# A change to a kernel

A Trainium2 kernel in raw Bass. Each change is traced through the code before it is run; then its result is given, and at the end why.

## The inputs

From the reference program:

~~~python
kernel_name = 'mk_recurrent_d2_jaxref_r8_5fe01c'
~~~

The reference program's inputs, by name, type and shape:

~~~text
L0_attn_x: float32 [32, 256, 128]
L0_attn_time_decay: float32 [128, 1]
L0_attn_time_first: float32 [128, 1]
L0_attn_time_mix: float32 [1, 1, 128]
L0_attn_Wk: float32 [128, 128]
L0_attn_Wv: float32 [128, 128]
L0_attn_Wr: float32 [128, 128]
L0_attn_Wo: float32 [128, 128]
L0_ffn_k0: bool [256, 512]
L0_ffn_k1: bool [512, 512]
L0_ffn_k2: bool [512, 128]
L0_ffn_s0: float32 []
L0_ffn_s1: float32 []
L0_ffn_s2: float32 []
L1_attn_W_in: float32 [128, 512]
L1_attn_conv_w: float32 [256, 1, 4]
L1_attn_conv_b: float32 [256]
L1_attn_W_x: float32 [256, 288]
L1_attn_W_dt: float32 [16, 256]
L1_attn_b_dt: float32 [256]
L1_attn_W_out: float32 [256, 128]
L1_ffn_shared_up: float32 [2, 64, 128]
L1_ffn_shared_down: float32 [2, 128, 64]
L1_ffn_routed_up: float32 [16, 64, 128]
L1_ffn_routed_down: float32 [16, 128, 64]
L1_ffn_router_w: float32 [16, 128]
~~~

## The kernel

This version passes the check below. Parts that the changes do not touch are left out, as marked.

~~~python
from contextlib import ExitStack
import math
import concourse.bass as bass
from concourse import mybir
ALU = mybir.AluOpType
ACT = mybir.ActivationFunctionType
AX = mybir.AxisListType
F32 = mybir.dt.float32
F16 = mybir.dt.float16
BF16 = mybir.dt.bfloat16
U8 = mybir.dt.uint8
P = 128
EPS = 1e-5
ARENA = 25 * 1024
WK_EPS = 1e-9
K_CAP = 60.0
SP_CAP = 30.0
XS = 2.0 ** 11
W0S = 2.0 ** -4
W1S = 2.0 ** -9
FS = 4.0 * 2.0 ** 2
ZS = 2.0 ** -21
SEM_NAMES = """
# ... lines 24 to 33 left out
def build(nc, A, out):
    B, T, C = A["L0_attn_x"].shape
    SEQ = 512 // T
    N = SEQ * T
    J = N // P
    G = B * T // N
    F = A["L0_ffn_k0"].shape[1]
    FC = F // P
    POOLED = 2
    DI = A["L1_attn_W_in"].shape[1] // 2
    IC = DI // P
    DS = A["L1_attn_W_dt"].shape[0]
    TAPS = A["L1_attn_conv_w"].shape[2]
    NR, E, _ = A["L1_ffn_routed_up"].shape
    NS = A["L1_ffn_shared_up"].shape[0]
    TOP_K = 4
    UC = (NS + NR) * E // P
    RC = NR * E // P
    assert G % 2 == 0
    GP = 3
    GV = RC - GP
    I_IN, I_UP, I_RW, I_WX, I_DT, I_CW, I_CB = range(7)
    NSC = 7
    XC_S, C_FAC, B_FAC, D_FAC = range(4)
    x_d = A["L0_attn_x"].rearrange("b t c -> (b t) c").rearrange("(g p j) c -> g p (j c)", p=P, j=J)
    out_d = out.rearrange("b t c -> (b t) c").rearrange("(g p j) c -> g p (j c)", p=P, j=J)
    with ExitStack() as ctx:
        def sb(name, shape, dt=F32):
            return ctx.enter_context(nc.sbuf_tensor(name, shape, dt))
        sem = {n: ctx.enter_context(nc.semaphore(n)) for n in SEM_NAMES}
        bank = [ctx.enter_context(nc.psum_tensor(f"bank{i}", [P, 512], F32)) for i in range(8)]
# ... lines 65 to 97 left out
        upH = sb("upH", [P, UC * P], F16)
        upL = sb("upL", [P, UC * P], F16)
        rwH = sb("rwH", [P, NR], F16)
        rwL = sb("rwL", [P, NR], F16)
        w_inH = sb("w_inH", [P, 2 * DI], F16)
        w_inL = sb("w_inL", [P, 2 * DI], F16)
        amax = sb("amax", [P, NSC])
        pow2 = sb("pow2", [P, NSC])
        wsc = sb("wsc", [P, NSC])
        inv = sb("inv", [P, NSC])
        xinv = sb("xinv", [P, 3])
        bnd = sb("bnd", [P, 2])
        fac = sb("fac", [P, 4])
        cws = sb("cws", [P, IC, TAPS])
        dnT = sb("dnT", [P, UC * P])
        wcH = sb("wcH", [P, IC, DI], F16)
        wcL = sb("wcL", [P, IC, DI], F16)
        wbs = sb("wbs", [P, IC])
        s1 = sb("s1", [P, IC, DS + 1])
        s1W = sb("s1W", [P, IC, P], F16)
        s2W = sb("s2W", [P, DI], F16)
        s2B = sb("s2B", [P, P], F16)
        st = sb("st", [P, J, 6])
        mv = sb("mv", [P, J, 2])
        ve = sb("ve", [P, J])
        rstd = sb("rstd", [P, J])
        xn = sb("xn", [P, J, P])
        xh = sb("xh", [P, N], F16)
        xl = sb("xl", [P, N], F16)
        thf = sb("thf", [P, N])
        gp = sb("gp", [P, N])
        sg = sb("sg", [P, N])
        prev = sb("prev", [P, SEQ, T])
        Pk = sb("Pk", [P, SEQ, T + 1])
        Pv = sb("Pv", [P, SEQ, T + 1])
        pe_ = sb("pe_", [P, J, NR + TOP_K])
        arena = sb("arena", [P, ARENA])
        used = {0: 0, 1: 0}
        def tile(layer, shape, dt=F32):
            size = math.prod(shape[1:]) * (2 if dt in (F16, BF16) else 4) // 4
            flat = arena[0:shape[0], used[layer]:used[layer] + size]
            used[layer] += size
            flat = flat if dt == F32 else flat.bitcast(dt)
            names = "abcd"[:len(shape) - 1]
            if len(names) == 1:
                return flat
            return flat.rearrange(f"p ({' '.join(names)}) -> p {' '.join(names)}", **dict(zip(names, shape[1:])))
        xm = tile(0, [P, N])
        ek = tile(0, [P, N])
# ... lines 147 to 182 left out
        H = tile(1, [P, IC, N])
# ... lines 184 to 211 left out
        WQ_ALL, WA_ALL, WK_ALL, WB_ALL = (16 * len(w) for w in (loads_q, loads_a, loads_k, loads_b))
# ... lines 213 to 218 left out
        UB, NB = len(up_b), len(up_b) + len(dn_b)
        assert len(up_b[-1]) == 2 and len(dn_b[-1]) == 1
        b_T, b_K, b_V, b_RX, b_Z0, b_Z1, b_S, b_F = bank
        q_T, q_Q, _, _, _, _, q_S, q_F = bank
        q_D = (bank[2], bank[3])
        q_U = (bank[4], bank[5])
        b_Z = ((b_K, b_V, b_Z0, b_Z1), (b_Z0, b_Z1, b_Z0, b_Z1))
        block = ctx.enter_context(nc.Block())
        def after(eng, semaphore, value):
            if not (isinstance(value, int) and value <= 0):
                eng.wait_ge(semaphore, value)
        def has(n):
            return not isinstance(n, int) or 0 <= n < G
        def at_most(n):
            return min(n, G) if isinstance(n, int) else n
        def bodies(eng, body, between={}):
            def peeled(n):
                body(n)
                if n in between:
                    between[n]()
            for n in range(3):
                peeled(n)
            with eng.Fori(3, G - 1) as n:
                body(n)
            for n in range(G - 1, G + 2):
                peeled(n)
        def paired(eng, body):
            for n in range(3):
                body(n, n % 2)
            with eng.Fori(0, (G - 4) // 2) as i:
                body(2 * i + 3, 1)
                body(2 * i + 4, 0)
            for n in range(G - 1, G + 2):
                body(n, n % 2)
        TAP_ORDER = ((0, 0), (0, 1), (1, 0), (0, 2), (1, 1), (1, 2))
        CONV_AT = {kt: i + 1 for i, kt in enumerate(TAP_ORDER)}
        CONV_DONE = [CONV_AT[k, TAPS - 2] for k in range(IC)]
        def xs_of(n):
            return x_all[:, bass.ds(n * N, N)]
        def seqs(ap):
            return ap.rearrange("p (s t) -> p s t", s=SEQ)
        @block.sync
        def _(sp):
            sp.dma_start(xs_of(0), x_d[0]).then_inc(sem["x_loaded"], 16)
            for dst, src in loads_q:
                sp.dma_start(dst, src).then_inc(sem["wq_loaded"], 16)
            sp.wait_ge(sem["x_loaded"], 16)
            sp.dma_start(xs_of(1), x_d[1]).then_inc(sem["x_loaded"], 16)
            sp.wait_ge(sem["rank_clear"], 2)
            for dst, src in loads_b:
                sp.dma_start(dst, src, allow_slow_non_contiguous=dst.shape[1] == IC).then_inc(sem["wb_loaded"], 16)
            with sp.Fori(2, G) as n:
                sp.wait_ge(sem["x_loaded"], n * 16)
                sp.dma_start(xs_of(n), x_d[bass.ds(n, 1)].rearrange("g p f -> (g p) f")).then_inc(sem["x_loaded"], 16)
            def store(n):
                sp.wait_ge(sem["b_out"], n + 1)
                dst = out_d[n] if isinstance(n, int) else out_d[bass.ds(n, 1)].rearrange("g p f -> (g p) f")
                sp.dma_start(dst, xs_of(n)).then_inc(sem["stored"], 16)
            for n in range(3):
                store(n)
            with sp.Fori(3, G) as n:
                store(n)
            sp.wait_ge(sem["stored"], 16 * G)
        @block.gpsimd
        def _(pool):
# ... lines 284 to 293 left out
            def normalise_step(n, ph, step):
# ... lines 295 to 299 left out
                elif step == 1:
                    after(pool, sem[ph + "xnT"], n)
                    g.tensor_tensor(xn[:, :, :], xs_of(n).rearrange("p (j c) -> p j c", j=J),
                                    mv[:, :, 0:1].to_broadcast([P, J, P]), ALU.subtract).then_inc(sem[ph + "centred"], 1)
                else:
                    pool.wait_ge(sem[ph + "rstd"], n + 1)
# ... lines 306 to 308 left out
            def normalise(n, ph):
                for step in range(3):
                    normalise_step(n, ph, step)
# ... lines 312 to 325 left out
            def layer0(n):
                f, m = n, n - 1
                if has(m):
                    for j in range(POOLED):
                        pool.wait_ge(sem["a_hi1"], FC * m + j + 1)
                        g.tensor_tensor(hl[:, 1, j, :], relu[:, j, :], hh[:, 1, j, :], ALU.subtract).then_inc(sem["a_low"], 1)
                    pool.wait_ge(sem["a_rec"], m + 1)
                    pool.wait_ge(sem["a_ysr"], m + 1)
# ... lines 334 to 347 left out
            def spread_of_rows(n):
                pool.wait_ge(sem["b_stat"], n + 1)
                g.tensor_tensor(ve[:, :], mv[:, :, 1], epsc[:, :], ALU.add).then_inc(sem["b_vareps"], 1)
                pool.wait_ge(sem["b_vareps"], n + 1)
                g.tensor_tensor(rstd[:, :], ve[:, :], neghalf[:, :], ALU.pow).then_inc(sem["b_rstd"], 1)
            def constants():
                pool.wait_ge(sem["absmax_ready"], NSC)
                g.partition_all_reduce(amax[:, :], amax[:, :], P, bass.bass_isa.ReduceOp.max).then_inc(sem["absmax_all"], 1)
            bodies(pool, layer0, {1: constants, G - 1: lambda: spread_of_rows(0)})
            def spread_gates(n):
                wide = [P, J, NR, P // NR]
                pool.wait_ge(sem["b_gt"], n + 1)
                pool.wait_ge(sem["b_rs"], n + 1)
                after(pool, sem["b_gtT"], n)
                g.tensor_tensor(gx[:, :, :, :], gt[:, :, :].unsqueeze(3).to_broadcast(wide),
                                rs[:, :].unsqueeze(2).unsqueeze(3).to_broadcast(wide), ALU.mult).then_inc(sem["b_gx"], 1)
            def layer1(n):
                f, m = n, n - 1
                if has(m):
                    for c in range(GV, RC):
                        pool.wait_ge(sem["b_act"], UC * m + c + 2)
                        after(pool, sem["b_down"], UC * m)
                        pool.wait_ge(sem["b_gate"], m + 1)
                        g.tensor_tensor(prod[:, c, :], act[:, c + 1, :], gate[:, :], ALU.mult).then_inc(sem["b_actp"], 1)
                if has(f) and has(f + 1):
                    spread_of_rows(f + 1)
                if has(f):
                    spread_gates(f)
                if has(m):
                    for k in range(IC):
                        pool.wait_ge(sem["b_cr"], IC * m + k + 1)
                        pool.wait_ge(sem["b_scan"], IC * m + k + 1)
                        after(pool, sem["b_s"], m)
                        g.tensor_tensor(yb[:, k, :], H[:, k, :], cr[:, k, :], ALU.mult).then_inc(sem["b_y"], 1)
            bodies(pool, layer1)
        @block.scalar
        def _(actv):
# ... lines 385 to 390 left out
            actv.wait_ge(sem["chan_ready"], 1)
            a.activation(tch[:, 1:2], tch[:, 0:1], ACT.Exp, scale=-1.0).then_inc(sem["chan_ready"], 1)
            a.activation(tch[:, 2:3], chan[:, 1:2], ACT.Exp).then_inc(sem["chan_ready"], 1)
            actv.wait_ge(sem["mix_ready"], 1)
            def high(layer, n, j):
                actv.wait_ge(sem[("a_z0", "a_z1")[layer]], FC * n + j + 1)
                if layer:
                    after(actv, sem["a_f"], n)
                src = b_Z[layer][j][:, :]
                if layer and j < POOLED:
                    after(actv, sem["a_low"], POOLED * n)
                    a.activation(relu[:, j, :], src, ACT.Relu).then_inc(sem["a_relu"], 1)
                    actv.wait_ge(sem["a_relu"], POOLED * n + j + 1)
                    src = relu[:, j, :]
                a.activation(hh[:, layer, j, :], src, ACT.Relu).then_inc(sem[("a_hi0", "a_hi1")[layer]], 1)
            def layer0(n):
                f, m = n, n - 1
                if has(f):
                    actv.wait_ge(sem["a_xnT"], f + 1)
                    after(actv, sem["a_xm"], f)
                    a.activation(prev[:, :, 1:T], seqs(b_T[:, :])[:, :, 0:T - 1], ACT.Copy,
                                 scale=tch[:, 3:4]).then_inc(sem["a_prev"], 1)
                    after(actv, sem["a_z0"], FC * f)
                    a.activation(xh[:, :], b_T[:, :], ACT.Copy, scale=XS).then_inc(sem["a_xh"], 1)
                if has(m):
                    high(1, m, 0)
# ... lines 417 to 423 left out
                if has(f):
                    actv.wait_ge(sem["a_ekm"], f + 1)
                    after(actv, sem["a_wk"], f)
                    a.activation(wkc[:, :], ekm[:, :], ACT.Copy, scale=tch[:, 2:3], bias=WK_EPS).then_inc(sem["a_wkc"], 1)
                if has(m):
                    high(1, m, 3)
                if has(f):
                    actv.wait_ge(sem["a_kv"], f + 1)
                    after(actv, sem["a_wkv"], f)
                    a.activation(kvc[:, :], kv[:, :], ACT.Copy, scale=tch[:, 2:3]).then_inc(sem["a_kvc"], 1)
                    actv.wait_ge(sem["a_r"], f + 1)
                    a.activation(thr[:, :], b_RX[:, :], ACT.Tanh, scale=0.5).then_inc(sem["a_thr"], 1)
                    high(0, f, 0)
                    actv.wait_ge(sem["a_thr"], f + 1)
                    after(actv, sem["a_ysr"], f)
                    a.activation(sr[:, :], thr[:, :], ACT.Copy, scale=0.5, bias=0.5).then_inc(sem["a_sr"], 1)
                    high(0, f, 1)
                    high(0, f, 2)
                    high(0, f, 3)
                if has(m):
                    actv.wait_ge(sem["a_f"], m + 1)
                    after(actv, sem["a_gp"], m)
                    if isinstance(m, int) and m == 0:
                        actv.wait_ge(sem["const_done"], 1)
                    a.activation(thf[:, :], b_F[:, :], ACT.Tanh, scale=c3[:, 2:3]).then_inc(sem["a_thf"], 1)
            def weights():
                turned_high(0)
                actv.wait_ge(sem["scales_ready"], 1)
                for i in range(UB):
                    actv.wait_ge(sem["prep_turned"], i + 1)
                    w = min(UC * P - 4 * i * P, 4 * P)
                    last = a.activation(upH[:, 4 * i * P:4 * i * P + w], (b_K, b_V)[i % 2][:, 0:w], ACT.Copy,
                                        scale=wsc[:, I_UP:I_UP + 1])
                    if i == UB - 1:
                        last = a.activation(rwH[:, :], (b_K, b_V)[i % 2][:, w:w + NR], ACT.Copy, scale=wsc[:, I_RW:I_RW + 1])
                    last.then_inc(sem["prep_high"], 1)
            def turned_high(n):
                actv.wait_ge(sem["b_xnT"], n + 1)
                after(actv, sem["b_up"], UC * n)
                a.activation(xh[:, :], q_T[:, :], ACT.Copy, scale=XS).then_inc(sem["b_xh"], 1)
            bodies(actv, layer0, {G: weights})
            GELU_SET, EXP_SET, SILU_SET = "gelu_and_others", "natural_log_exp_and_others", "silu_and_others"
            def layer1(n, par):
                f, m, t = n, n - 1, n - 2
                def gates_out():
                    actv.wait_ge(sem["b_gtT"], m + 1)
                    after(actv, sem["b_actg"], GV * m)
                    after(actv, sem["b_actp"], GP * m)
                    a.activation(gate[:, :], q_Q[:, :], ACT.Copy).then_inc(sem["b_gate"], 1)
                def ffn_silu():
                    actv.wait_ge(sem["b_down"], UC * (t + 1))
                    after(actv, sem["b_sg"], t)
                    a.activation(gp[:, :], q_F[:, :], ACT.Silu).then_inc(sem["b_g"], 1)
                def conv_input(k):
                    actv.wait_ge(sem["b_xin"], IC * f + k + 1)
                    after(actv, sem["b_conv"], IC * f * (TAPS - 1))
                    after(actv, sem["b_xc"], IC * f)
                    a.activation(u[:, k, :], q_U[k][:, :], ACT.Identity, scale=cws[:, k, TAPS - 1:TAPS],
                                 bias=cb[:, k:k + 1]).then_inc(sem["b_u0"], 1)
                def res_silu(k):
                    actv.wait_ge(sem["b_res"], IC * f + k + 1)
                    if has(t):
                        actv.wait_ge(sem["b_cr"], IC * t + k + 1)
                    a.activation(r[:, par, k, :], (q_T, q_S)[k][:, :], ACT.Silu,
                                 scale=xinv[:, I_IN:I_IN + 1]).then_inc(sem["b_r"], 1)
                def high_z():
                    actv.wait_ge(sem["b_z"], m + 1)
                    after(actv, sem["b_b"], m)
                    a.activation(z[:, :], q_D[0][:, :], ACT.Copy, scale=ZS).then_inc(sem["b_zh"], 1)
                def step_size(k):
                    actv.wait_ge(sem["b_d"], IC * m + k + 1)
                    after(actv, sem["b_delta"], IC * m)
                    a.activation(xdt[:, k, :], q_D[1 - k][:, :], ACT.Identity, scale=fac[:, D_FAC:D_FAC + 1],
                                 bias=bdt[:, k:k + 1]).then_inc(sem["b_xdt"], 1)
                def conv_silu(k):
                    actv.wait_ge(sem["b_conv"], IC * f * (TAPS - 1) + CONV_DONE[k])
                    if has(t):
                        actv.wait_ge(sem["b_bx"], IC * t + IC)
                    a.activation(xc[:, par, k, :], u[:, k, :], ACT.Silu).then_inc(sem["b_xc"], 1)
                def exponential(k):
                    actv.wait_ge(sem["b_xdt"], IC * m + k + 1)
                    a.activation(e_[:, k, :], xdt[:, k, :], ACT.Exp).then_inc(sem["b_e"], 1)
                def logarithm(k):
                    actv.wait_ge(sem["b_em"], IC * m + k + 1)
                    a.activation(e_[:, k, :], e_[:, k, :], ACT.Ln, bias=1.0).then_inc(sem["b_ln"], 1)
                def high_xc(k):
                    actv.wait_ge(sem["b_xc"], IC * f + k + 1)
                    after(actv, sem["b_c"], IC * f)
                    a.activation(xch[:, k, :], xc[:, par, k, :], ACT.Copy, scale=fac[:, XC_S:XC_S + 1]).then_inc(sem["b_xch"], 1)
                def gelu(c):
                    actv.wait_ge(sem["b_up"], UC * f + c + 1)
                    if has(m):
                        if c > GV:
                            actv.wait_ge(sem["b_actp"], GP * m + c - GV)
                        elif c:
                            actv.wait_ge(sem["b_actg"], GV * m + c)
                        else:
                            actv.wait_ge(sem["b_down"], UC * m + 1)
                    a.activation(act[:, c, :], q_U[c % 2][:, :], ACT.Gelu, scale=xinv[:, I_UP:I_UP + 1]).then_inc(sem["b_act"], 1)
                if has(m):
                    gates_out()
                if has(t):
                    ffn_silu()
                if has(f):
                    conv_input(0)
                    conv_input(1)
                if has(m):
                    high_z()
                    step_size(0)
                if has(f):
                    res_silu(0)
                if has(m):
                    step_size(1)
                if has(f):
                    res_silu(1)
                    conv_silu(0)
                    conv_silu(1)
                a.preload_act_table_set(EXP_SET)
                if has(m):
                    exponential(0)
                    exponential(1)
                if has(f):
                    actv.wait_ge(sem["b_lg"], f + 1)
                    after(actv, sem["b_gt"], f)
                    a.activation(pe_[:, :, 0:NR], lg[:, :, :], ACT.Exp, scale=xinv[:, I_RW:I_RW + 1]).then_inc(sem["b_pe"], 1)
                    high_xc(0)
                if has(m):
                    logarithm(0)
                    logarithm(1)
                a.preload_act_table_set(GELU_SET)
                if has(f):
                    gelu(0)
                    gelu(1)
                    high_xc(1)
                    for c in range(2, UC):
                        gelu(c)
                if has(f) and has(f + 1):
                    turned_high(f + 1)
                a.preload_act_table_set(SILU_SET)
            a.preload_act_table_set(SILU_SET)
            paired(actv, layer1)
        @block.vector
        def _(dve):
            v = nc.vector
            steps = [0]
            def link(ins):
                steps[0] += 1
                ins.then_inc(sem["chain"], 1)
                dve.wait_ge(sem["chain"], steps[0])
            def row_stats(n):
                for j in range(J):
                    last = v.bn_stats(st[:, j, :], x_all[:, bass.ds(n * N + j * P, P)])
                last.then_inc(sem["bn_done"], 1)
            def row_moments(ready):
                for j in range(J):
                    last = v.bn_aggr(mv[:, j, :], st[:, j, :])
                last.then_inc(ready, 1)
# ... lines 581 to 584 left out
            def links(*instructions):
                for ins in instructions:
                    steps[0] += 1
                    ins.then_inc(sem["chain"], 1)
                dve.wait_ge(sem["chain"], steps[0])
# ... lines 590 to 608 left out
            def low(layer, n, j):
                dve.wait_ge(sem[("a_hi0", "a_hi1")[layer]], FC * n + j + 1)
                v.scalar_tensor_tensor(hl[:, layer, j, :], b_Z[layer][j][:, :], 0.0, hh[:, layer, j, :],
                                       ALU.max, ALU.subtract).then_inc(sem[("a_lo0", "a_lo1")[layer]], 1)
            def layer0(n):
                f, m, t = n, n - 1, n - 2
                ahead = has(f) and has(f + 1)
                if has(f):
# ... lines 617 to 625 left out
                    after(dve, sem["a_z0"], FC * f)
                    v.scalar_tensor_tensor(xl[:, :], b_T[:, :], XS, xh[:, :], ALU.mult, ALU.subtract).then_inc(sem["a_xl"], 1)
                    if ahead:
                        row_moments(sem["a_stat"])
# ... lines 630 to 674 left out
            def magnitudes():
                flat = "p a b -> p (a b)"
                dve.wait_ge(sem["wb_loaded"], WB_ALL)
                dve.wait_ge(sem["const_ready"], 9)
                for i, w in ((I_IN, w_in[:, :]), (I_UP, up_n[:, :, :].rearrange(flat)), (I_RW, rw_n[:, :]),
                             (I_WX, wx[:, :, :].rearrange(flat)), (I_DT, wdt[:, :]),
                             (I_CW, cw[:, :, :].rearrange(flat)), (I_CB, cb[:, :])):
                    v.tensor_reduce(amax[0:w.shape[0], i:i + 1], w, AX.X, ALU.max,
                                    apply_absolute_value=True).then_inc(sem["absmax_ready"], 1)
            def col(t, i):
                return t[:, i:i + 1]
# ... lines 686 to 688 left out
                def pow2_of(dst, src):
                    return v.tensor_scalar(dst.bitcast(mybir.dt.int32), src.bitcast(mybir.dt.int32), 0x7F800000,
                                           None, ALU.bitwise_and)
# ... lines 692 to 708 left out
            def matrices():
# ... lines 710 to 716 left out
                def halves(high, low, src, factor):
                    link(v.tensor_scalar(high, src, factor, None, ALU.mult))
                    return v.scalar_tensor_tensor(low, src, factor, high, ALU.mult, ALU.subtract)
# ... lines 720 to 728 left out
                v.scalar_tensor_tensor(s1W[:, :, 96:96 + DS + 1], s1[:, :, :], col(wsc, I_WX), s1W[:, :, 96:96 + DS + 1],
                                       ALU.mult, ALU.subtract)
                v.scalar_tensor_tensor(s2W[64:96, :], wdt[64:96, :], wsc[64:96, I_DT:I_DT + 1], s2W[64:96, :],
                                       ALU.mult, ALU.subtract)
                for r in (0, 32, 96):
                    last = v.memset(s2B[r:r + 1, :], 1.0)
                last.then_inc(sem["prep_sbuf"], 1)
            def turned_matrices():
                flat = "p a b -> p (a b)"
                turned_low(0)
                for i in range(NB):
                    ps = (b_K, b_V)[i % 2]
                    b = i if i < UB else i - UB
                    w = min(UC * P - 4 * b * P, 4 * P)
                    part = slice(4 * b * P, 4 * b * P + w)
                    if i < UB:
                        dve.wait_ge(sem["prep_high"], i + 1)
                        last = v.scalar_tensor_tensor(upL[:, part], ps[:, 0:w], col(wsc, I_UP), upH[:, part],
                                                      ALU.mult, ALU.subtract)
                    else:
                        dve.wait_ge(sem["prep_turned"], i + 1)
                        last = v.tensor_copy(dnT[:, part], ps[:, 0:w])
                    if i == UB - 1:
                        last = v.scalar_tensor_tensor(rwL[:, :], ps[:, w:w + NR], col(wsc, I_RW), rwH[:, :],
                                                      ALU.mult, ALU.subtract)
                    last.then_inc(sem["prep_out"], 1)
            def turned_low(n):
                dve.wait_ge(sem["b_xh"], n + 1)
                after(dve, sem["b_up"], UC * n)
                v.scalar_tensor_tensor(xl[:, :], q_T[:, :], XS, xh[:, :], ALU.mult, ALU.subtract).then_inc(sem["b_xl"], 1)
            def normalised(n):
                dve.wait_ge(sem["b_rstd"], n + 1)
                after(dve, sem["b_xnT"], n)
                for j in range(J):
                    last = v.tensor_scalar(xn[:, j, :], x_all[:, bass.ds(n * N + j * P, P)], mv[:, j, 0:1],
                                           rstd[:, j:j + 1], ALU.subtract, ALU.mult)
                last.then_inc(sem["b_xn"], 1)
            bodies(dve, layer0, {0: magnitudes, 2: scales, G - 1: matrices, G: turned_matrices})
            def top_four(n):
                dve.wait_ge(sem["b_pe"], n + 1)
                v.reduce_sum(sm[:, :], pe_[:, :, 0:NR], AX.X).then_inc(sem["b_sum"], 1)
                for j in range(J):
# ... lines 771 to 780 left out
            def gates(n):
                dve.wait_ge(sem["b_rep"], n + 1)
                v.tensor_tensor(gt[:, :, :], pe_[:, :, 0:NR], rep[:, :, 0:NR], ALU.subtract).then_inc(sem["b_gt"], 1)
            def conv(n, k, t):
                if t == 0:
                    dve.wait_ge(sem["b_u0"], IC * n + k + 1)
                else:
                    dve.wait_ge(sem["b_conv"], IC * n * (TAPS - 1) + CONV_AT[k, t - 1])
                back = TAPS - 1 - t
                uk = seqs(u[:, k, :])[:, :, back:]
                v.scalar_tensor_tensor(uk, seqs(q_U[k][:, :])[:, :, 0:T - back], cws[:, k, t:t + 1], uk, ALU.mult, ALU.add)\
                    .then_inc(sem["b_conv"], 1)
            def layer1(n, par):
                f, m, t = n, n - 1, n - 2
                ahead = has(f) and has(f + 1)
                def gated(c):
                    dve.wait_ge(sem["b_act"], UC * m + c + 2)
                    after(dve, sem["b_down"], UC * m)
                    dve.wait_ge(sem["b_gate"], m + 1)
                    v.tensor_tensor(prod[:, c, :], act[:, c + 1, :], gate[:, :],
                                    ALU.mult).then_inc(sem["b_actg"], 1)
                def low_z():
                    dve.wait_ge(sem["b_zh"], m + 1)
                    v.scalar_tensor_tensor(z[32:64, :], q_D[0][32:64, :], ZS, z[32:64, :], ALU.mult,
                                           ALU.subtract).then_inc(sem["b_zl"], 1)
                def cap(k):
                    dve.wait_ge(sem["b_e"], IC * m + k + 1)
                    v.tensor_scalar(e_[:, k, :], e_[:, k, :], math.exp(SP_CAP), None, ALU.min).then_inc(sem["b_em"], 1)
                def softplus(k):
                    dve.wait_ge(sem["b_ln"], IC * m + k + 1)
                    v.tensor_tensor(delta[:, k, :], xdt[:, k, :], e_[:, k, :], ALU.max).then_inc(sem["b_delta"], 1)
                def output_weight(k):
                    dve.wait_ge(sem["b_c"], IC * m + k + 1)
                    dve.wait_ge(sem["b_r"], IC * m + k + 1)
                    after(dve, sem["b_y"], IC * m)
                    v.scalar_tensor_tensor(cr[:, k, :], q_D[1 - k][:, :], fac[:, C_FAC:C_FAC + 1], r[:, 1 - par, k, :],
                                           ALU.mult, ALU.mult).then_inc(sem["b_cr"], 1)
                def low_xc(k):
                    dve.wait_ge(sem["b_xch"], IC * f + k + 1)
                    v.scalar_tensor_tensor(xcl[:, k, :], xc[:, par, k, :], fac[:, XC_S:XC_S + 1], xch[:, k, :],
                                           ALU.mult, ALU.subtract).then_inc(sem["b_xcl"], 1)
                def scan_input(k):
                    v.scalar_tensor_tensor(bx[:, k, :], q_T[:, :], fac[:, B_FAC:B_FAC + 1], xc[:, 1 - par, k, :],
                                           ALU.mult, ALU.mult).then_inc(sem["b_bx"], 1)
                def state(k):
                    dve.wait_ge(sem["b_bx"], IC * m + k + 1)
                    dve.wait_ge(sem["b_delta"], IC * m + k + 1)
                    after(dve, sem["b_y"], IC * m)
                    for s in range(SEQ):
                        w = slice(s * T, (s + 1) * T)
                        last = v.tensor_tensor_scan(H[:, k, w], delta[:, k, w], bx[:, k, w], 0.0, ALU.mult, ALU.add)
                    last.then_inc(sem["b_scan"], 1)
                if ahead:
                    if isinstance(f, int) and f == G - 2:
                        dve.wait_ge(sem["a_x1"], G)
                    row_stats(f + 1)
                if has(t):
                    dve.wait_ge(sem["b_g"], t + 1)
                    dve.wait_ge(sem["b_s"], t + 1)
                    after(dve, sem["b_sgT"], t)
                    v.tensor_tensor(sg[:, :], q_S[:, :], gp[:, :], ALU.mult).then_inc(sem["b_sg"], 1)
                if has(f):
                    lp = q_Q[:, 0:J * NR].rearrange("p (j r) -> p j r", r=NR)
                    if ahead:
                        dve.wait_ge(sem["bn_done"], G + f + 2)
                    dve.wait_ge(sem["b_rout"], f + 1)
                    v.tensor_reduce(mx[:, :], lp, AX.X, ALU.max).then_inc(sem["b_mx"], 1)
                if ahead:
                    row_moments(sem["b_stat"])
                if has(f):
                    dve.wait_ge(sem["b_mx"], f + 1)
                    after(dve, sem["b_pe"], f)
                    v.tensor_tensor(lg[:, :, :], lp, mx[:, :].unsqueeze(2).to_broadcast([P, J, NR]),
                                    ALU.subtract).then_inc(sem["b_lg"], 1)
                if has(m):
                    gated(0)
                if has(f):
                    for k, tap in TAP_ORDER[:3]:
                        conv(f, k, tap)
                if has(m):
                    low_z()
                if has(f):
                    for k, tap in TAP_ORDER[3:]:
                        conv(f, k, tap)
                if ahead:
                    normalised(f + 1)
                if has(m):
                    gated(1)
                    gated(2)
                    output_weight(0)
                    gated(3)
                    cap(0)
                    cap(1)
# ... lines 874 to 881 left out
                    gated(4)
                    dve.wait_ge(sem["b_b"], m + 1)
                    scan_input(0)
                    scan_input(1)
                    softplus(0)
                    softplus(1)
                    state(0)
                    state(1)
                if has(f):
                    low_xc(0)
                    low_xc(1)
                if ahead:
                    turned_low(f + 1)
            paired(dve, layer1)
        @block.tensor
        def _(pe):
            def mm(ps, lhsT, rhs, start=True, stop=True):
                return nc.tensor.matmul(ps, lhsT, rhs, start=start, stop=stop)
            def split3(ps, wh, wl, h, l):
                mm(ps, wh, h, True, False)
                mm(ps, wh, l, False, False)
                return mm(ps, wl, h, False, True)
            def turn_rows(ps):
                for j in range(J):
                    last = nc.tensor.transpose(ps[:, j::J], xn[:, j, :], ident[:, :])
                return last
            def turn_back(ps):
                for j in range(J):
                    last = nc.tensor.transpose(ps[:, j * P:(j + 1) * P], sg[:, j::J], ident[:, :])
                return last
            pe.wait_ge(sem["wq_loaded"], WQ_ALL)
            pe.wait_ge(sem["ident_ready"], 1)
# ... lines 914 to 916 left out
            def layer0(n):
                f, m, t = n, n - 1, n - 2
                def hidden0(j):
                    if j < 2:
                        pe.wait_ge(sem[("a_ek", "a_kv")[j]], f + 1)
                    elif has(m):
                        pe.wait_ge(sem["a_lo1"], (FC - POOLED) * m + j - POOLED + 1)
                    mm(b_Z[0][j][:, :], w0[:, j * P:(j + 1) * P], xh[:, :], True, False)
                    mm(b_Z[0][j][:, :], w0[:, j * P:(j + 1) * P], xl[:, :], False, True).then_inc(sem["a_z0"], 1)
                def hidden1(j):
                    if j < 2:
                        pe.wait_ge(sem["a_lo0"], FC * m + FC)
                    else:
                        pe.wait_ge(sem["a_relu"], POOLED * m + j - 1)
                    for k in range(FC):
                        w = w1[:, k, j * P:(j + 1) * P]
                        mm(b_Z[1][j][:, :], w, hh[:, 0, k, :], k == 0, False)
                        last = mm(b_Z[1][j][:, :], w, hl[:, 0, k, :], False, k == FC - 1)
                    last.then_inc(sem["a_z1"], 1)
                if has(f):
                    pe.wait_ge(sem["a_xn"], f + 1)
                    after(pe, sem["a_xl"], f)
                    turn_rows(b_T).then_inc(sem["a_xnT"], 1)
                if has(m):
                    if isinstance(m, int) and m == 0:
# ... lines 942 to 949 left out
                if has(f):
# ... lines 951 to 953 left out
                    after(pe, sem["a_ek"], f)
                    mm(b_K[:, :], wsqT[:, 0, :], xm[:, :]).then_inc(sem["a_k"], 1)
                    after(pe, sem["a_kv"], f)
                    mm(b_V[:, :], wsqT[:, 1, :], xm[:, :]).then_inc(sem["a_v"], 1)
                if has(m):
                    hidden1(2)
                    hidden1(3)
                if has(f):
                    if has(t):
                        pe.wait_ge(sem["a_x1"], t + 1)
                    mm(b_RX[:, :], wsqT[:, 2, :], xm[:, :]).then_inc(sem["a_r"], 1)
                    pe.wait_ge(sem["a_xl"], f + 1)
                    if isinstance(f, int) and f == 0:
# ... lines 967 to 969 left out
                if has(m):
                    after(pe, sem["a_gp"], m)
                    for k in range(FC):
# ... lines 973 to 976 left out
                        mm(b_F[:, :], w2[:, k, :], hh[:, 1, k, :], k == 0, False)
                        last = mm(b_F[:, :], w2[:, k, :], hl[:, 1, k, :], False, k == FC - 1)
                    last.then_inc(sem["a_f"], 1)
                if has(m):
                    pe.wait_ge(sem["a_y"], m + 1)
                    after(pe, sem["a_sg"], m)
                    mm(b_S[:, :], wsqT[:, 3, :], ya[:, :]).then_inc(sem["a_s"], 1)
            def weights():
                pe.wait_ge(sem["b_xn"], 1)
                turn_rows(q_T).then_inc(sem["b_xnT"], 1)
                for i, batch in enumerate(batches):
                    if i >= 2:
                        pe.wait_ge(sem["prep_out"], i - 1)
                    col = 0
                    for src, width in batch:
                        rows, cols = src.shape[0], src.shape[1]
                        last = nc.tensor.transpose((b_K, b_V)[i % 2][0:cols, col:col + rows], src, ident[0:rows, 0:rows])
                        col += rows
                    last.then_inc(sem["prep_turned"], 1)
            bodies(pe, layer0, {G: weights})
            def xc_product(ps, wh, wl, i):
                w = slice(i * P, (i + 1) * P)
                for k in range(IC):
                    mm(ps[:, :], wh[:, k, w], xch[:, k, :], k == 0, False)
                    mm(ps[:, :], wh[:, k, w], xcl[:, k, :], False, False)
                    last = mm(ps[:, :], wl[:, k, w], xch[:, k, :], False, k == IC - 1)
                return last
            def layer1(n, par):
                f, m, t = n, n - 1, n - 2
                def product_in(ps, i):
                    w = slice(i * P, (i + 1) * P)
                    return split3(ps[:, :], w_inH[:, w], w_inL[:, w], xh[:, :], xl[:, :])
                def conv_in(i):
                    if has(m):
                        pe.wait_ge(sem["b_act"], UC * m + UC - 1 + i)
                    product_in(q_U[i], i).then_inc(sem["b_xin"], 1)
                def residual_in(i):
                    if i == 0:
                        after(pe, sem["b_bx"], IC * m)
                    elif has(t):
                        pe.wait_ge(sem["b_sg"], t + 1)
                    product_in((q_T, q_S)[i], IC + i).then_inc(sem["b_res"], 1)
                def low_rank():
                    after(pe, sem["b_cr"], IC * m)
                    for k in range(IC):
                        mm(q_D[0][:, :], s1W[:, k, :], xch[:, k, :], k == 0, False)
                        last = mm(q_D[0][:, :], s1W[:, k, :], xcl[:, k, :], False, k == IC - 1)
                    last.then_inc(sem["b_z"], 1)
                def steps(i):
                    pe.wait_ge(sem["b_zl"], m + 1)
                    mm(q_D[1 - i][:, :], s2W[:, i * P:(i + 1) * P], z[:, :]).then_inc(sem["b_d"], 1)
                def output_weights(i):
                    pe.wait_ge(sem["b_xdt"], IC * m + i + 1)
                    xc_product(q_D[1 - i], wcH, wcL, i).then_inc(sem["b_c"], 1)
                def expert_in(c):
                    if c >= 2:
                        pe.wait_ge(sem["b_act"], UC * f + c - 1)
                    else:
                        pe.wait_ge(sem["b_conv"], IC * f * (TAPS - 1) + CONV_DONE[c])
                    w = slice(c * P, (c + 1) * P)
                    split3(q_U[c % 2][:, :], upH[:, w], upL[:, w], xh[:, :], xl[:, :]).then_inc(sem["b_up"], 1)
                def expert_out(c):
                    if c > GV:
                        pe.wait_ge(sem["b_actp"], GP * m + c - GV)
                    elif c:
                        pe.wait_ge(sem["b_actg"], GV * m + c)
                    else:
                        pe.wait_ge(sem["b_act"], UC * m + 1)
                        after(pe, sem["b_g"], m)
                    h = prod[:, c - 1, :] if c else act[:, 0, :]
                    mm(q_F[:, :], dnT[:, c * P:(c + 1) * P], h, c == 0, c == UC - 1).then_inc(sem["b_down"], 1)
                def gates_turned():
                    pe.wait_ge(sem["b_gx"], f + 1)
                    pe.wait_ge(sem["b_lg"], f + 1)
                    if has(t):
                        pe.wait_ge(sem["b_out"], t + 1)
                    for j in range(J):
                        last = nc.tensor.transpose(q_Q[:, j::J], gx[:, j, :, :].rearrange("p r i -> p (r i)"), ident[:, :])
                    last.then_inc(sem["b_gtT"], 1)
                if has(f):
                    pe.wait_ge(sem["b_xl"], f + 1)
                    conv_in(0)
                    conv_in(1)
                    after(pe, sem["b_gate"], f)
                    for j in range(J):
                        ps = q_Q[:, j * NR:(j + 1) * NR]
                        mm(ps, xh[:, j::J], rwH[:, :], True, False)
                        mm(ps, xl[:, j::J], rwH[:, :], False, False)
                        last = mm(ps, xh[:, j::J], rwL[:, :], False, True)
                    last.then_inc(sem["b_rout"], 1)
                if has(m):
                    pe.wait_ge(sem["b_xcl"], IC * m + IC)
                    low_rank()
                if has(f):
                    residual_in(0)
                    residual_in(1)
                if has(t):
                    pe.wait_ge(sem["b_sg"], t + 1)
                    if has(f):
                        pe.wait_ge(sem["b_lg"], f + 1)
                    elif has(m):
                        pe.wait_ge(sem["b_gate"], m + 1)
                    else:
                        pe.wait_ge(sem["b_out"], t)
                    turn_back(q_Q).then_inc(sem["b_sgT"], 1)
                if has(m):
# ... lines 1083 to 1088 left out
                    if has(f):
                        pe.wait_ge(sem["b_r"], IC * f + 1)
                    else:
                        pe.wait_ge(sem["b_bx"], IC * m)
                    mm(q_T[:, :], s2B[:, :], z[:, :]).then_inc(sem["b_b"], 1)
                    expert_out(2)
                    expert_out(3)
                    expert_out(4)
                if has(f):
                    expert_in(0)
                    expert_in(1)
                for c in range(2, UC):
                    if has(f):
                        expert_in(c)
                    if has(m) and c >= 5:
                        expert_out(c)
                    if has(f) and c == 5:
                        gates_turned()
                    if has(f) and has(f + 1) and c == 6:
                        pe.wait_ge(sem["b_xn"], f + 2)
                        if has(m):
                            pe.wait_ge(sem["b_bx"], IC * m + IC)
                        else:
                            pe.wait_ge(sem["b_r"], IC * f + 1)
                        turn_rows(q_T).then_inc(sem["b_xnT"], 1)
                if has(m):
                    pe.wait_ge(sem["b_y"], IC * m + IC)
                    if has(f):
                        pe.wait_ge(sem["b_r"], IC * f + IC)
                    for k in range(IC):
                        last = mm(q_S[:, :], w_out[:, k, :], yb[:, k, :], k == 0, k == IC - 1)
                    last.then_inc(sem["b_s"], 1)
            pe.wait_ge(sem["a_x1"], G)
            pe.wait_ge(sem["prep_out"], NB)
            pe.wait_ge(sem["prep_sbuf"], 1)
            paired(pe, layer1)
_INS = ["L0_attn_x", "L0_attn_time_decay", "L0_attn_time_first", "L0_attn_time_mix", "L0_attn_Wk", "L0_attn_Wv",
# ... lines 1126 to 1129 left out
def kernel(**inputs):
# ... lines 1131 to 1133 left out
    from concourse.bass_utils import run_bass_kernel_spmd as _run
    nc = _bacc.Bacc("TRN2", target_bir_lowering=False, num_devices=1)
    arrays, args = {}, {}
    for name in _INS:
# ... lines 1138 to 1141 left out
        args[name] = nc.dram_tensor(f"in_{name}", a.shape, _mybir.dt.from_np(a.dtype), kind="ExternalInput").ap()
    out = nc.dram_tensor("out_0", inputs["L0_attn_x"].shape, F32, kind="ExternalOutput").ap()
# ... lines 1144 to 1147 left out
~~~

## The check

Each version is built for the chip and then run in the instruction-level simulator with its race detector on. The run must end, and the outputs must be finite and agree with the reference within bounds. A version can fail by a data race, a semaphore race, a deadlock, NaN or inf, wrong values, a read of memory that it has not written, or a refusal by the build. The simulator fills memory that was never written with NaN and refuses most reads of bytes that still belong to an earlier tile.

## Change 1, to the kernel above

~~~diff
--- before.py
+++ after.py
@@ -124,6 +124,8 @@
         xn = sb("xn", [P, J, P])
         xh = sb("xh", [P, N], F16)
         xl = sb("xl", [P, N], F16)
+        xh_ = sb("xh_", [P, N], F16)
+        xl_ = sb("xl_", [P, N], F16)
         thf = sb("thf", [P, N])
         gp = sb("gp", [P, N])
         sg = sb("sg", [P, N])
@@ -457,18 +459,18 @@
                     if i == UB - 1:
                         last = a.activation(rwH[:, :], (b_K, b_V)[i % 2][:, w:w + NR], ACT.Copy, scale=wsc[:, I_RW:I_RW + 1])
                     last.then_inc(sem["prep_high"], 1)
-            def turned_high(n):
+            def turned_high(n, par=0, ps=q_T):
                 actv.wait_ge(sem["b_xnT"], n + 1)
-                after(actv, sem["b_up"], UC * n)
-                a.activation(xh[:, :], q_T[:, :], ACT.Copy, scale=XS).then_inc(sem["b_xh"], 1)
+                after(actv, sem["b_up"], UC * (n - 1))
+                a.activation((xh, xh_)[par][:, :], ps[:, :], ACT.Copy, scale=XS).then_inc(sem["b_xh"], 1)
             bodies(actv, layer0, {G: weights})
             GELU_SET, EXP_SET, SILU_SET = "gelu_and_others", "natural_log_exp_and_others", "silu_and_others"
             def layer1(n, par):
                 f, m, t = n, n - 1, n - 2
                 def gates_out():
-                    actv.wait_ge(sem["b_gtT"], m + 1)
-                    after(actv, sem["b_actg"], GV * m)
-                    after(actv, sem["b_actp"], GP * m)
+                    actv.wait_ge(sem["b_gtT"], f + 1)
+                    after(actv, sem["b_actg"], GV * f)
+                    after(actv, sem["b_actp"], GP * f)
                     a.activation(gate[:, :], q_Q[:, :], ACT.Copy).then_inc(sem["b_gate"], 1)
                 def ffn_silu():
                     actv.wait_ge(sem["b_down"], UC * (t + 1))
@@ -519,16 +521,15 @@
                             actv.wait_ge(sem["b_actg"], GV * m + c)
                         else:
                             actv.wait_ge(sem["b_down"], UC * m + 1)
-                    a.activation(act[:, c, :], q_U[c % 2][:, :], ACT.Gelu, scale=xinv[:, I_UP:I_UP + 1]).then_inc(sem["b_act"], 1)
-                if has(m):
-                    gates_out()
+                    a.activation(act[:, c, :], q_U[(c + 1) % 2][:, :], ACT.Gelu, scale=xinv[:, I_UP:I_UP + 1]).then_inc(sem["b_act"], 1)
                 if has(t):
                     ffn_silu()
+                if has(m):
+                    high_z()
                 if has(f):
                     conv_input(0)
                     conv_input(1)
                 if has(m):
-                    high_z()
                     step_size(0)
                 if has(f):
                     res_silu(0)
@@ -557,8 +558,9 @@
                     high_xc(1)
                     for c in range(2, UC):
                         gelu(c)
-                if has(f) and has(f + 1):
-                    turned_high(f + 1)
+                        if c == 5 and has(f + 1):
+                            turned_high(f + 1, 1 - par, q_D[1])
+                    gates_out()
                 a.preload_act_table_set(SILU_SET)
             a.preload_act_table_set(SILU_SET)
             paired(actv, layer1)
@@ -752,10 +754,10 @@
                         last = v.scalar_tensor_tensor(rwL[:, :], ps[:, w:w + NR], col(wsc, I_RW), rwH[:, :],
                                                       ALU.mult, ALU.subtract)
                     last.then_inc(sem["prep_out"], 1)
-            def turned_low(n):
+            def turned_low(n, par=0, ps=q_T):
                 dve.wait_ge(sem["b_xh"], n + 1)
-                after(dve, sem["b_up"], UC * n)
-                v.scalar_tensor_tensor(xl[:, :], q_T[:, :], XS, xh[:, :], ALU.mult, ALU.subtract).then_inc(sem["b_xl"], 1)
+                after(dve, sem["b_up"], UC * (n - 1))
+                v.scalar_tensor_tensor((xl, xl_)[par][:, :], ps[:, :], XS, (xh, xh_)[par][:, :], ALU.mult, ALU.subtract).then_inc(sem["b_xl"], 1)
             def normalised(n):
                 dve.wait_ge(sem["b_rstd"], n + 1)
                 after(dve, sem["b_xnT"], n)
@@ -839,6 +841,8 @@
                     dve.wait_ge(sem["b_s"], t + 1)
                     after(dve, sem["b_sgT"], t)
                     v.tensor_tensor(sg[:, :], q_S[:, :], gp[:, :], ALU.mult).then_inc(sem["b_sg"], 1)
+                if has(m):
+                    low_z()
                 if has(f):
                     lp = q_Q[:, 0:J * NR].rearrange("p (j r) -> p j r", r=NR)
                     if ahead:
@@ -857,8 +861,6 @@
                 if has(f):
                     for k, tap in TAP_ORDER[:3]:
                         conv(f, k, tap)
-                if has(m):
-                    low_z()
                 if has(f):
                     for k, tap in TAP_ORDER[3:]:
                         conv(f, k, tap)
@@ -891,7 +893,7 @@
                     low_xc(0)
                     low_xc(1)
                 if ahead:
-                    turned_low(f + 1)
+                    turned_low(f + 1, 1 - par, q_D[1])
             paired(dve, layer1)
         @block.tensor
         def _(pe):
@@ -1003,9 +1005,10 @@
                 return last
             def layer1(n, par):
                 f, m, t = n, n - 1, n - 2
+                XH, XL = (xh, xh_)[par], (xl, xl_)[par]
                 def product_in(ps, i):
                     w = slice(i * P, (i + 1) * P)
-                    return split3(ps[:, :], w_inH[:, w], w_inL[:, w], xh[:, :], xl[:, :])
+                    return split3(ps[:, :], w_inH[:, w], w_inL[:, w], XH[:, :], XL[:, :])
                 def conv_in(i):
                     if has(m):
                         pe.wait_ge(sem["b_act"], UC * m + UC - 1 + i)
@@ -1032,9 +1035,9 @@
                     if c >= 2:
                         pe.wait_ge(sem["b_act"], UC * f + c - 1)
                     else:
-                        pe.wait_ge(sem["b_conv"], IC * f * (TAPS - 1) + CONV_DONE[c])
+                        pe.wait_ge(sem["b_conv"], IC * f * (TAPS - 1) + CONV_DONE[1 - c])
                     w = slice(c * P, (c + 1) * P)
-                    split3(q_U[c % 2][:, :], upH[:, w], upL[:, w], xh[:, :], xl[:, :]).then_inc(sem["b_up"], 1)
+                    split3(q_U[(c + 1) % 2][:, :], upH[:, w], upL[:, w], XH[:, :], XL[:, :]).then_inc(sem["b_up"], 1)
                 def expert_out(c):
                     if c > GV:
                         pe.wait_ge(sem["b_actp"], GP * m + c - GV)
@@ -1053,6 +1056,9 @@
                     for j in range(J):
                         last = nc.tensor.transpose(q_Q[:, j::J], gx[:, j, :, :].rearrange("p r i -> p (r i)"), ident[:, :])
                     last.then_inc(sem["b_gtT"], 1)
+                if has(m):
+                    pe.wait_ge(sem["b_xcl"], IC * m + IC)
+                    low_rank()
                 if has(f):
                     pe.wait_ge(sem["b_xl"], f + 1)
                     conv_in(0)
@@ -1060,13 +1066,10 @@
                     after(pe, sem["b_gate"], f)
                     for j in range(J):
                         ps = q_Q[:, j * NR:(j + 1) * NR]
-                        mm(ps, xh[:, j::J], rwH[:, :], True, False)
-                        mm(ps, xl[:, j::J], rwH[:, :], False, False)
-                        last = mm(ps, xh[:, j::J], rwL[:, :], False, True)
+                        mm(ps, XH[:, j::J], rwH[:, :], True, False)
+                        mm(ps, XL[:, j::J], rwH[:, :], False, False)
+                        last = mm(ps, XH[:, j::J], rwL[:, :], False, True)
                     last.then_inc(sem["b_rout"], 1)
-                if has(m):
-                    pe.wait_ge(sem["b_xcl"], IC * m + IC)
-                    low_rank()
                 if has(f):
                     residual_in(0)
                     residual_in(1)
@@ -1104,13 +1107,10 @@
                         expert_out(c)
                     if has(f) and c == 5:
                         gates_turned()
-                    if has(f) and has(f + 1) and c == 6:
+                    if has(f) and has(f + 1) and c == 4:
                         pe.wait_ge(sem["b_xn"], f + 2)
-                        if has(m):
-                            pe.wait_ge(sem["b_bx"], IC * m + IC)
-                        else:
-                            pe.wait_ge(sem["b_r"], IC * f + 1)
-                        turn_rows(q_T).then_inc(sem["b_xnT"], 1)
+                        after(pe, sem["b_cr"], IC * (m + 1))
+                        turn_rows(q_D[1]).then_inc(sem["b_xnT"], 1)
                 if has(m):
                     pe.wait_ge(sem["b_y"], IC * m + IC)
                     if has(f):
~~~

### Trace

1. Hunks in order.
   - New SBUF tensors `xh_`, `xl_`, [128,512] F16.
   - ACT `turned_high(n, par, ps)`: buffer by parity, source by argument, `b_up` wait now `UC*(n-1)`.
   - `gates_out` indices go m to f.
   - `gelu` reads `q_U[(c+1)%2]`; the call of `gates_out` leaves the head of the body.
   - `high_z` now precedes `conv_input`.
   - `turned_high(f+1, 1-par, q_D[1])` comes after `gelu(5)`, and `gates_out()` after the gelus.
   - DVE `turned_low` changes likewise; `low_z` moves up to just after `sg`.
   - PE uses `XH`/`XL`; `expert_in` swaps banks and `CONV_DONE`; `low_rank` moves to the head; `turn_rows` goes to `q_D[1]` at c == 4 under a `b_cr` wait.

2. Constants. `len(up_b[-1]) == 2` and `len(dn_b[-1]) == 1`, with four chunks per batch, suggest UC % 4 == 1. The printed calls `gated(0)` to `gated(4)` give GV = 5, so RC = 8 and UC = 9 with one shared chunk. `TAP_ORDER` ends at tap 2, so TAPS = 4, IC = 2 and `CONV_DONE` = [4, 6]. Banks: `q_T` 0, `q_Q` 1, `q_D` 2 and 3, `q_U` 4 and 5, `q_S` 6, `q_F` 7.

3. New names and parity. `turned_high(0)` and `turned_low(0)` in the layer-0 tails use par 0 and `q_T`, filling `xh`, `xl`. Body n=0, par 0, reads `xh`, `xl` and fills `xh_`, `xl_` for group 1. Body n=1 reads those. `paired` uses par 1 for 2i+3 and par 0 for 2i+4; G is even, so G-1 has par 1 and was filled by body G-2. Every read has its writer. `pe.wait_ge(sem["b_xl"], f + 1)` precedes every read of `XH`/`XL`.

4. Can the writer overtake readers? In body f, the write for f+1 lands in the buffer of group f-1. `after(actv, sem["b_up"], UC * (n - 1))` with n = f+1 is UC·f, reached when the nine `expert_in` of group f-1 are complete. Its input, routing and residual products came earlier on PE, and the Trainium skill says matmuls start and complete in program order. The DVE read of the old high half precedes `b_xl`, hence those products. At f=0 the value is 0 and the new buffer has no earlier reader; at n=0 it is -9 and skipped. Both writers are covered.

5. Bank 3 before the turn: body f writes it in `steps(0)` and `output_weights(0)`. ACT `step_size(0)` reads it before `b_xdt`, which `output_weights` awaits. DVE `output_weight(0)` reads it before `b_cr`. The turn waits for `b_cr` ≥ IC·(m+1), both increments of group m. At f=0 nothing of m exists; the layer-0 contents of bank 3 (`b_RX`) are behind PE's `a_x1` ≥ G wait.

6. Bank 3 after the turn: ACT reads after `b_xnT`, DVE after `b_xh`, so the two readers are ordered. In body f+1, does `low_rank`, now ahead of the `b_xl` wait, overwrite it? No: it writes `q_D[0]`, bank 2, after `b_cr` ≥ IC·m, which ends the earlier DVE reads there. Bank 3 is next touched by `steps(0)`. The wait `b_xl` ≥ f+1 lies ahead of it whenever f exists; at n=G the last turned group, G-1, was already awaited in body G-1. The middle `steps` calls are in left-out lines; the order rests on the printed block they sit in.

7. Lost implication: before, `b_xl` came after all gelus of the previous body; now it follows only `gelu(5)`. Is `conv_in` still safe? With UC = 9, `gelu(7)` reads `q_U[0]` and `gelu(8)` reads `q_U[1]`. `conv_in(0)` waits for 9m+8, which includes `gelu(7)`; `conv_in(1)` waits for 9m+9. The swap makes the explicit waits sufficient. An even UC would fail here, and step 2 excludes it.

8. Experts: `expert_in(0)` overwrites bank 5, whose last conv read is (1,2), position 6; it waits for `CONV_DONE[1]` = 6. `expert_in(1)` overwrites bank 4 and waits for 4. For c ≥ 2, bank (c+1)%2 was read by `gelu(c-2)`, and `b_act` ≥ 9f+c-1 counts it.

9. Gates: `gates_out` for f waits for `b_gtT` f+1, from c == 5 in the same PE body. It overwrites `gate` after `b_actg` ≥ 5f and `b_actp` ≥ 3f, all readers of group m. `q_Q` is next written by routing of f+1, which waits for `b_gate` ≥ f+1. At n=G, `turn_back` waits for `b_gate` ≥ G, issued in body G-1. The call sits under `has(f)`, so there are exactly G increments. `gate` for group 0 comes earlier than before, but its `b_gtT` follows PE's `a_x1`, `prep_out` and `prep_sbuf` waits.

10. The `z` path: `low_rank` needs `b_xcl` 2m+2 from the end of the previous DVE body. ACT then runs `ffn_silu`, whose `b_down` ≥ 9(t+1) was finished in the previous PE body, then `high_z`. `after(actv, sem["b_b"], m)` protects the old `z` from `steps` and `s2B`, both earlier on PE. `low_z` waits for `b_zh`; `steps` waits for `b_zl`. `low_z` does not depend on conv or routing, so its place before `mx` makes no cycle. The chain `low_rank`, `high_z`, `low_z` depends only on earlier bodies.

11. Deadlock around c == 4. PE waits for `b_xn` f+2: DVE reaches `normalised(f+1)` after the convs, fed by PE's earlier `conv_in`; Pool's `spread_of_rows(f+1)` needs `b_stat`, and its earlier product waits are for group m. PE also waits for `b_cr` 2f: `output_weight` needs `b_c` and an old `b_r`. The call for k=1 and `top_four` are left out or partly so; `top_four` begins with `b_pe`, which ACT issues before any gelu. The printed DVE waits up to `state` need no PE work after the turn. `gelu(5)` awaits `gated(4)`, which has only group-m waits. PE's `expert_in(5)` follows the turn and needs `gelu(3)`, so ACT reaches `turned_high`. `gates_out` is last on ACT, and `gates_turned` needs `b_gx` from work that precedes it. No cycle appears.

12. `q_T`: the turn left it, so its two removed waits guarded nothing now written. `residual_in(0)` waits for `b_bx` ≥ 2m, and the `s2B` product for `b_r` or `b_bx`. The initial `q_T` turn is behind `b_xl` ≥ 1.

13. `xn` reuse: `normalised(f+1)` waits for `b_xnT` ≥ f+1, the turn of group f, complete in the previous body. Of the remaining shared buffers, `act` keeps explicit waits by `b_actg`/`b_actp`/`b_down`, `xch` by `b_c`, `r` by `b_cr`. The new operands are F16 SBUF outputs and F32 PSUM inputs, with one PSUM input for DVE, which is legal. Growth is 2 KiB per partition; the full total cannot be formed.

14. Forecast: no fault is met. The riskiest new access is the turn into bank 3, closed by `after(pe, sem["b_cr"], IC * (m + 1))` before it and the `b_xl` wait after. The next is `conv_in` against the late gelus, closed by UC = 9 with the swapped banks. The residual risk lies in left-out DVE and PE lines and in SBUF space.

Verdict before the run: it passes the check (chance of passing: 86 in 100).

### Result

The version passed the check.

## Why change 1 passed

A near version failed with a data race:

~~~text
PsumBankConflict: PSUM bank conflict (core 0): Activation READ(bank4) and the earlier PE WRITE(bank4) both use PSUM bank 4, partitions 0-31, and nothing orders them: the earlier instruction is PE instruction #1053 and engine Activation is only synchronized with PE instructions through #1046.
Prior Instruction I-3180 :  PE Matmult out=[dt.float32@bank4_set:[[512, 128], [1, 512]]] in=[dt.float16@xh__set:[[512, 128], [1, 512]], dt.float16@w_inL_set:[[512, 128], [1, 128]]] start_tensor_calc=False stop_tensor_calc=True tile_size=(128, 128) tile_position=(0, 0)  update:S[b_xin]++1
[cut]
~~~

From that version to this one:

~~~diff
--- before.py
+++ after.py
@@ -522,5 +522,5 @@
                         else:
                             actv.wait_ge(sem["b_down"], UC * m + 1)
-                    a.activation(act[:, c, :], q_U[c % 2][:, :], ACT.Gelu, scale=xinv[:, I_UP:I_UP + 1]).then_inc(sem["b_act"], 1)
+                    a.activation(act[:, c, :], q_U[(c + 1) % 2][:, :], ACT.Gelu, scale=xinv[:, I_UP:I_UP + 1]).then_inc(sem["b_act"], 1)
                 if has(t):
                     ffn_silu()
@@ -1036,7 +1036,7 @@
                         pe.wait_ge(sem["b_act"], UC * f + c - 1)
                     else:
-                        pe.wait_ge(sem["b_conv"], IC * f * (TAPS - 1) + CONV_DONE[c])
+                        pe.wait_ge(sem["b_conv"], IC * f * (TAPS - 1) + CONV_DONE[1 - c])
                     w = slice(c * P, (c + 1) * P)
-                    split3(q_U[c % 2][:, :], upH[:, w], upL[:, w], XH[:, :], XL[:, :]).then_inc(sem["b_up"], 1)
+                    split3(q_U[(c + 1) % 2][:, :], upH[:, w], upL[:, w], XH[:, :], XL[:, :]).then_inc(sem["b_up"], 1)
                 def expert_out(c):
                     if c > GV:
~~~

The weak place is `conv_in(0)` of the next group against the last gelus of the current one. In the kernel before the change, `turned_high` stood after every gelu, so PE's `b_xl` wait covered them. Now it follows `gelu(5)`, and only `pe.wait_ge(sem["b_act"], UC * m + UC - 1 + i)` remains.

The printed batch assert and `gated(0)` to `gated(4)` give UC = 9, so `conv_in(0)` waits for 9m+8, which counts `gelu(7)` but not `gelu(8)`. With `q_U[(c + 1) % 2]`, `gelu(7)` reads bank 4 and `gelu(8)` bank 5, matching `conv_in(0)` and `conv_in(1)`. `CONV_DONE[1 - c]` makes the first two expert products wait for the convs on the banks they now overwrite.

The near version used `q_U[c % 2]`, so `gelu(8)` read bank 4. Its message names a `b_xin` product from `xh_` and `w_inL` into bank 4, which is `conv_in(0)`. The ACT reader is likely `gelu(8)` of group 0. From #1046, its `expert_in(8)`, four `low_rank` matmuls and three of `split3` reach #1053. The deciding rule comes from the message and agrees with the Trainium skill's PSUM page: two engines on one bank and quadrant must be ordered.

The trace in hindsight. The forecast was right. Step 7 decided it: with UC = 9 the 9m+8 wait covers `gelu(7)`, now the last reader of bank 4, and 9m+9 covers `gelu(8)` on bank 5. Step 8 closed the matching swap of `CONV_DONE`. Step 14 ranked the bank 3 turn above this place, while the near run broke at this one. Steps 6 and 11 leaned on left-out `steps`, `output_weight` and `top_four` lines, and step 13 could not form the SBUF total. The pass settles those doubts for the build and the simulator only; a run on a chip is not run.

To carry over. When a conversion that fed a later wait is moved ahead of the last reads of alternating PSUM banks, recount for each bank which read the remaining wait counts, using the parity of the chunk count.
